# A change to a kernel

A Trainium2 kernel in raw Bass. Each change is traced through the code before it is run; then its result is given, and at the end why.

## The inputs

From the reference program:

~~~python
kernel_name = 'mk_macaron_d1_jaxref_r8_e9f776'
_drawn_inputs = setup_inputs
def setup_inputs(seed: int=0):
    np.random.seed(seed)
    _w = jnp.asarray
    def _L0_attn_setup():
        import jax, jax.numpy as jnp
        import numpy as np
        DILATION_RATE = 4
        SEGMENT_SIZE = 64
        key = jax.random.key(seed)
        x = jax.random.normal(key, (4, 1024, 128), dtype=jnp.float32)
        return {'x': x}
    _L0_attn_in = _L0_attn_setup()
    def _L0_ffn_setup():
        import jax, jax.numpy as jnp
        import numpy as np
        B, S, D, H, E, K, F = (1, 128, 128, 16, 8, 2, 512)
        def layernorm(x, g, b, eps=1e-05):
            m = x.mean(-1, keepdims=True)
            v = ((x - m) ** 2).mean(-1, keepdims=True)
            return (x - m) * jax.lax.rsqrt(v + eps) * g + b
        key = jax.random.key(seed)
        ks = jax.random.split(key, 8)
        n = lambda k, shape, sc: jax.random.normal(k, shape, dtype=jnp.float32) * sc
        return {'x': n(ks[0], (B, S, D), 1.0), 'w_qkv': n(ks[1], (D, 3 * D), D ** (-0.5)), 'w_o': n(ks[2], (D, D), D ** (-0.5)), 'g1': jnp.ones((D,), jnp.float32), 'b1': jnp.zeros((D,), jnp.float32), 'wg': n(ks[3], (D, E), D ** (-0.5)), 'w1': n(ks[4], (E, D, F), D ** (-0.5)), 'bb1': jnp.zeros((E, F), jnp.float32), 'w2': n(ks[5], (E, F, D), F ** (-0.5)), 'bb2': jnp.zeros((E, D), jnp.float32), 'g2': jnp.ones((D,), jnp.float32), 'b2': jnp.zeros((D,), jnp.float32)}
    _L0_ffn_in = _L0_ffn_setup()
    _d = {'L0_attn_x': _L0_attn_in['x'], 'L0_ffn_w_qkv': _L0_ffn_in['w_qkv'], 'L0_ffn_w_o': _L0_ffn_in['w_o'], 'L0_ffn_g1': _L0_ffn_in['g1'], 'L0_ffn_b1': _L0_ffn_in['b1'], 'L0_ffn_wg': _L0_ffn_in['wg'], 'L0_ffn_w1': _L0_ffn_in['w1'], 'L0_ffn_bb1': _L0_ffn_in['bb1'], 'L0_ffn_w2': _L0_ffn_in['w2'], 'L0_ffn_bb2': _L0_ffn_in['bb2'], 'L0_ffn_g2': _L0_ffn_in['g2'], 'L0_ffn_b2': _L0_ffn_in['b2']}
    _x0 = _d['L0_attn_x']
    _d['L0_attn_x'] = jax.random.normal(jax.random.fold_in(jax.random.key(seed), 1), (16, 256, 128), dtype=_x0.dtype)
    del _x0
    return _d
def setup_inputs(seed=0):
    import zlib
    import numpy as np
    out = dict(_drawn_inputs(seed))
    spreads = {'L0_ffn_g1': (1.0, 0.2),
     'L0_ffn_b1': (0.0, 0.1),
     'L0_ffn_bb1': (0.0, 0.303),
     'L0_ffn_bb2': (0.0, 0.1),
     'L0_ffn_g2': (1.0, 0.2),
     'L0_ffn_b2': (0.0, 0.1)}
    factors = {}
    for name, (base, spread) in spreads.items():
        noise = np.random.default_rng([zlib.crc32(name.encode()), seed]).standard_normal(out[name].shape)
        drawn = base * np.exp(spread * noise) if base else spread * noise
        out[name] = jnp.asarray(drawn.astype(out[name].dtype))
    for name, factor in factors.items():
        out[name] = (out[name] * factor).astype(out[name].dtype)
    return out
~~~

## The kernel

This version passes the check below. Parts that the changes do not touch are left out, as marked.

~~~python
from contextlib import ExitStack
import concourse.bass as bass
from concourse import mybir
ALU = mybir.AluOpType
ACT = mybir.ActivationFunctionType
AX = mybir.AxisListType
F32 = mybir.dt.float32
BF16 = mybir.dt.bfloat16
U32 = mybir.dt.uint32
I32 = mybir.dt.int32
P = 128
SEQS, S, D = 16, 256, 128
HEADS, HD = 16, 8
E, F = 8, 512
RATE = 4
PHASE = S // RATE
CHUNKS = SEQS // 2
TOK = 2 * S
TT = TOK // P
FC = F // P
GROUPS = 4
EPS = 1e-5
MASKED = -1e30
SLOT = 32
BLOCKS = S // SLOT
JOBS = 2 * CHUNKS
SET_SIZES = (2, 2, 2, 2, 2, 2, 2, 2)
SETS = len(SET_SIZES)
FIRST_JOB = tuple(sum(SET_SIZES[:s]) for s in range(SETS + 1))
SET_OF = tuple(s for s in range(SETS) for _ in range(SET_SIZES[s]))
SET_TT = max(SET_SIZES) * TT
BATCH = 3
def set_tiles(s):
    return (2 * SET_SIZES[s] * TT * P + E * (P - 1)) // P
def set_batches(s):
    return -(-set_tiles(s) // BATCH)
FIRST_TILE = tuple(sum(set_tiles(i) for i in range(s)) for s in range(SETS + 1))
FIRST_BATCH = tuple(sum(set_batches(i) for i in range(s)) for s in range(SETS + 1))
TILES = max(set_tiles(s) for s in range(SETS))
TILE_SET = tuple(s for s in range(SETS) for _ in range(set_tiles(s)))
BATCH_SET = tuple(s for s in range(SETS) for _ in range(set_batches(s)))
RING = 4
PROBS = 3
WEIGHTS = 6
KEPT = 6
DEPTH = 3
ACTS = 4
ROW = 2 * F + FC + D
LAST_TILE = FIRST_TILE[SETS - 1]
SPARE = min(10, set_tiles(SETS - 1) - WEIGHTS)
def batch_tiles(s, q):
    return range(BATCH * q, min(BATCH * q + BATCH, set_tiles(s)))
def first_slot(s):
    return SET_TT - SET_SIZES[s] * TT
PLACES = {
    "scores0": -1.927, "scores1": -1.378, "exps0": 0.322, "exps1": 0.83, "weigh0": 1.451, "weigh1": 1.679,
    "scores2": -1.076, "scores3": -0.617, "exps2": 1.342, "exps3": 1.854, "weigh2": 2.082, "weigh3": 2.444,
    "expand": -2.689, "shift": -0.093, "rows0": 2.655, "rows1": 2.849, "norm": -4.189, "norm_apply": -3.923,
    "turn": -3.515, "project1": -3.248, "spread1": -3.541, "project0": -2.856, "spread0": -1.55, "values": -1.895,
    "bias": -1.2, "residual": 1.522, "merge": 5.196, "attn_out": 5.35, "mid_norm": 5.725, "mid_norm_apply": 6.114,
    "turn_mid": 6.856, "route": 7.124, "gate": 7.191, "rank": 11.86, "scatter0": 11.876, "scatter1": 11.917,
    "scatter2": 12.578, "scatter3": 13.235, "load_tiles0": 13.754, "load_tiles": 12.816, "load_weights0": 13.277,
    "load_weights1": 13.29, "load_weights2": 13.802, "turn_tiles0": 14.681, "turn_tiles": 14.346, "first0": 14.982,
    "first1": 15.055, "first2": 15.098, "second0": 15.141, "second1": 15.277, "second2": 15.361,
    "store_tiles": 15.433, "gather0": 22.948, "gather1": 23.074, "gather2": 23.31, "gather3": 23.765,
    "combine": 24.171, "end_norm": 24.584, "end_norm_apply": 24.789, "end_add": 24.937, "store": 27.354,
    "long_norm": 25.066, "long_norm_apply": 25.299, "long_turn": 25.391, "long_scores0": 25.706,
    "long_scores1": 25.871, "long_values0": 26.626, "long_values1": 26.909, "scatter4": 13.9, "scatter5": 14.5,
}
ENGINES = {
    "PE": ("turn", "project", "bias", "values", "scores", "exps", "weigh", "rows", "merge", "attn_out", "turn_mid",
           "route", "rank", "turn_tiles", "first", "second", "long_turn", "long_scores", "long_values"),
    "ACT": ("turn", "project", "bias", "exps", "weigh", "merge", "gate", "turn_tiles", "first", "long_turn", "long_scores"),
    "DVE": ("norm", "norm_apply", "project", "values", "expand", "scores", "shift", "rows", "attn_out",
            "mid_norm", "mid_norm_apply", "turn_mid", "route", "gate", "rank", "second", "combine", "end_norm", "end_norm_apply",
            "end_add", "long_norm", "long_norm_apply", "long_values"),
    "POOL": ("exps", "residual", "norm", "mid_norm", "mid_norm_apply", "scatter", "gather", "end_norm",
             "end_norm_apply", "long_norm"),
    "SP": ("spread", "load_tiles", "load_weights", "store_tiles", "store"),
}
BY_SEQUENCE = ("scores", "exps", "weigh", "expand", "shift", "rows")
BY_SET = ("rank", "scatter", "load_tiles", "turn_tiles", "store_tiles", "first", "second", "load_weights")
def set_of(piece):
    kind, no = piece[0], piece[1] if len(piece) > 1 else 0
    if kind in BY_SET:
        return no
    return SET_OF[no // 2 if kind in BY_SEQUENCE else no + CHUNKS if kind == "store" else no]
def turn_of(piece):
    kind, no = piece[0], piece[1] if len(piece) > 1 else 0
    if kind in BY_SET:
        return 0 if kind == "rank" else piece[2]
    if kind in BY_SEQUENCE:
        return no - 2 * FIRST_JOB[set_of(piece)]
    return (no + CHUNKS if kind == "store" else no) - FIRST_JOB[set_of(piece)]
def stretch_of(s):
    return {0: 0, 1: 1, SETS - 2: 3, SETS - 1: 4}.get(s, 2)
def make_orders():
    found = []
    def put(half, name, *piece):
        found.append((half, name, piece))
    put(0, "bias", "bias")
    for n in range(2 * JOBS):
        for j in range(GROUPS):
            for kind in ("scores", "exps", "weigh"):
                put(2 * n, f"{kind}{j}", kind, n, j)
        put(2 * n, "expand", "expand", n)
        put(2 * n, "shift", "shift", n)
        for qt in range(2):
            put(2 * n, f"rows{qt}", "rows", n, qt)
    for m in range(JOBS):
        for kind in ("norm", "norm_apply", "turn", "values", "residual", "merge", "attn_out", "mid_norm",
                     "mid_norm_apply", "turn_mid", "route", "gate"):
            put(4 * m, kind, kind, m)
        for which in range(2):
            put(4 * m, f"project{which}", "project", m, which)
            put(4 * m, f"spread{which}", "spread", m, which)
    for s in range(SETS):
        at = 4 * FIRST_JOB[s + 1] - 8
        put(at, "rank", "rank", s)
        for t in range(SET_SIZES[s] * TT):
            put(at, f"scatter{t // 2}", "scatter", s, t)
        for q in range(set_batches(s)):
            step = at + q
            put(step, "load_tiles" if q else "load_tiles0", "load_tiles", s, q)
            put(step, "turn_tiles" if q else "turn_tiles0", "turn_tiles", s, q)
            for n, t in enumerate(batch_tiles(s, q)):
                if s == SETS - 1 and WEIGHTS <= t < WEIGHTS + SPARE:
                    put(at + 1 + 0.01 * (t - WEIGHTS + 1), "load_weights2", "load_weights", s, t)
                else:
                    put(step, f"load_weights{n}", "load_weights", s, t)
                for kind in ("first", "second"):
                    put(step, f"{kind}{n}", kind, s, t)
            put(step, "store_tiles", "store_tiles", s, q)
        for m in range(FIRST_JOB[s], FIRST_JOB[s + 1]):
            c = m - FIRST_JOB[s]
            done = at + set_batches(s) - 8
            for tt in range(TT):
                put(done + c, f"gather{tt}", "gather", m, tt)
            for kind in ("combine", "end_norm", "end_norm_apply", "end_add"):
                put(done + c, kind, kind, m)
            if m >= CHUNKS:
                put(done + c, "store", "store", m - CHUNKS)
            else:
                for kind in ("long_norm", "long_norm_apply", "long_turn"):
                    put(done + 2 * c, kind, kind, m)
                for b in range(2):
                    put(done + 2 * c, f"long_scores{b}", "long_scores", m, b)
                    put(done + 2 * c, f"long_values{b}", "long_values", m, b)
    def place(half, name, piece):
        return half + PLACES[name]
    orders = {}
    for engine, kinds in ENGINES.items():
        own = [f for f in found if f[2][0] in kinds]
        orders[engine] = [piece for _, _, piece in sorted(own, key=lambda f: place(*f))]
    return orders
ORDER = make_orders()
IN_RING = ("turn", "project", "bias", "values", "weigh", "rows", "merge", "attn_out", "turn_mid", "route", "rank",
           "turn_tiles", "first", "second", "long_turn", "long_scores", "long_values")
RING_NO = {p: n for n, p in enumerate(p for p in ORDER["PE"] if p[0] in IN_RING)}
QUAD_NO = {p: n for n, p in enumerate(p for p in ORDER["PE"] if p[0] in ("scores", "exps"))}
EXP_NO = {p: n for n, p in enumerate(p for p in ORDER["PE"] if p[0] == "exps")}
EXP_KINDS, GELU_KINDS = ("exps", "gate", "long_scores"), ("first",)
def table_changes():
    used = [p for p in ORDER["ACT"] if p[0] in EXP_KINDS + GELU_KINDS]
    first = [b for a, b in zip(used, used[1:]) if (a[0] in GELU_KINDS) != (b[0] in GELU_KINDS)]
    return {p: (p[0] in GELU_KINDS, no) for no, p in enumerate(first)}
NEW_TABLE = table_changes()
def build(nc, x, w_qkv, w_o, g1, b1, wg, w1, bb1, w2, bb2, g2, b2, out):
    x_phases = x.rearrange("(c q) (n h g) d -> c g n q h d", q=2, h=2, g=2)
    out_phases = out.rearrange("(c q) (n h g) d -> c g n q h d", q=2, h=2, g=2)
    parts = nc.dram_tensor("query_key_parts", [2, 2, P, TOK], F32, kind="Internal").ap()
    packed = nc.dram_tensor("expert_weights", [E * P, ROW], F32, kind="Internal").ap()
    packed_of = packed.rearrange("(e p) n -> e p n", e=E)
    sorted_h = [nc.dram_tensor(f"sorted_rows{i}", [TILES * P, D], F32, kind="Internal").ap() for i in range(DEPTH)]
    sorted_y = [nc.dram_tensor(f"sorted_outputs{i}", [TILES * P, D], F32, kind="Internal").ap() for i in range(DEPTH)]
    with ExitStack() as ctx:
        def sb(name, shape, dt=F32):
            return ctx.enter_context(nc.sbuf_tensor(name, shape, dt))
        def sem(name):
            return ctx.enter_context(nc.semaphore(name))
        def sems(name, n):
            return [sem(f"{name}{i}") for i in range(n)]
        wqkv, wo, wgate = sb("wqkv", [P, 3 * D]), sb("wo", [P, D]), sb("wgate", [P, E])
        bb1_rows, bb1_t = sb("bb1_rows", [E * FC, P]), sb("bb1_t", [P, E * FC])
        g1_row, b1_row = sb("g1_row", [P, D]), sb("b1_row", [P, D])
        g2_row, b2_row = sb("g2_row", [P, D]), sb("b2_row", [P, D])
        g2_half, b2_half = sb("g2_half", [P, D]), sb("b2_half", [P, D])
        ident, causal = sb("ident", [P, P]), sb("causal", [P, P], BF16)
        four_ident, block_mask = sb("four_ident", [P, 4, SLOT], BF16), sb("block_mask", [P, SLOT], BF16)
        head_of = sb("head_of", [P, 4])
        before_bf, ones_bf = sb("before_bf", [P, P], BF16), sb("ones_bf", [P, P], BF16)
        row_of = sb("row_of", [P, SLOT])
        expert_no, steps_of = sb("expert_no", [P, E]), sb("steps_of", [P, SET_TT])
        tile_start, tiles_before = sb("tile_start", [P, TILES]), sb("tiles_before", [P, E, E])
        zeros = sb("zeros", [P, D])
        xs = sb("xs", [P, CHUNKS * TT, D])
        xn = sb("xn", [P, 4, TT, D])
        xn_t = sb("xn_t", [P, TOK])
        qk = sb("qk", [P, 2, 2, TOK])
        q_heads = sb("q_heads", [P, 2, BLOCKS, 4, SLOT])
        q4, k4 = sb("q4", [P, GROUPS, TOK]), sb("k4", [P, 2, GROUPS, TOK])
        q4s = sb("q4s", [P, 2, GROUPS, S])
        values = sb("values", [P, 2, TT, HEADS, SLOT])
        probs = sb("probs", [P, PROBS, 4, 3 * P])
        shift_cols, shift_rows = sb("shift_cols", [P, BLOCKS, SLOT]), sb("shift_rows", [P, S])
        attn_t = sb("attn_t", [P, 2, GROUPS, S])
        denom = sb("denom", [P, 2, HEADS])
        attn, attn_feat = sb("attn", [P, TT, D]), sb("attn_feat", [P, TOK])
        stats, moments = sb("stats", [P, 4, TT, 6]), sb("moments", [P, 4, TT, 2])
        var_eps, rstd, power = sb("var_eps", [P, 4, TT]), sb("rstd", [P, 4, TT]), sb("power", [P, TT])
        h_rows = sb("h_rows", [P, KEPT, TT, D])
        h_t = attn_feat
        logits = sb("logits", [P, TT, E])
        top8, top8_at = sb("top8", [P, TT, 8]), sb("top8_at", [P, TT, 8], U32)
        top_at = sb("top_at", [P, 2, TT])
        gap, gap_exp, gate_den = sb("gap", [P, TT]), sb("gap_exp", [P, TT]), sb("gate_den", [P, TT])
        gates = sb("gates", [P, 8, 2, TT])
        chosen = sb("chosen", [P, 2, 2, SET_TT, E])
        chosen_bf = sb("chosen_bf", [P, 2, SET_TT + 1, E], BF16)
        steps, tiles_e = sb("steps", [P, E, SET_TT]), sb("tiles_e", [P, E])
        bases, base_e = sb("bases", [P, E, E]), sb("base_e", [P, E])
        places, place_of = sb("places", [P, SET_TT, E]), sb("place_of", [P, 2, SET_TT, E])
        place_f, place = sb("place_f", [P, 2, SET_TT]), sb("place", [P, DEPTH, 2 * SET_TT], U32)
        passed, expert_f = sb("passed", [1, TILES, E - 1]), sb("expert_f", [1, TILES])
        expert_at = sb("expert_at", [1, DEPTH, TILES], I32)
        tile_rows = sb("tile_rows", [P, 2, BATCH, D])
        tile_t = sb("tile_t", [P, 2, BATCH, P])
        weights = sb("weights", [P, WEIGHTS, ROW])
        act = sb("act", [P, ACTS, FC, P])
        tile_y = sb("tile_y", [P, 2, BATCH, D])
        picked = sb("picked", [P, 2, 2, TT, D])
        long_xn = sb("long_xn", [P, TT, 132])
        long_xn_t = sb("long_xn_t", [P, TOK])
        long_e = sb("long_e", [P, 2, 2, P])
        long_rec = sb("long_rec", [P, TT])
        one_in, one_out = sb("one_in", [P, 1]), sb("one_out", [P, 1])
        ps_quad = ctx.enter_context(nc.psum_tensor("ps_quad", [P, 4, 512], F32))
        ps_ring = ctx.enter_context(nc.psum_tensor("ps_ring", [P, RING, 512], F32))
        w_in, small_in, x_in = sem("w_in"), sem("small_in"), sems("x_in", CHUNKS)
        const_dve, const_pool = sem("const_dve"), sem("const_pool")
        bias_ready, halved, packed_in = sem("bias_ready"), sem("halved"), sem("packed_in")
        values_cleared = sem("values_cleared")
        zeroed = sem("zeroed")
        ring_full, ring_free = sem("ring_full"), sems("ring_free", RING)
        pair_full, pair_free = sems("pair_full", 2), sems("pair_free", 2)
        dve_done = sem("dve_done")
        xn_ready, mid_ready, h_scaled, h_ready = sem("xn_ready"), sem("mid_ready"), sem("h_scaled"), sem("h_ready")
        parts_out = sems("parts_out", 2)
        parts_in = [sems("queries_in", 2), sems("keys_in", 2)]
        expanded, shift_ready, selected = sem("expanded"), sem("shift_ready"), sem("selected")
        gap_ready, gap_exp_ready = sem("gap_ready"), sem("gap_exp_ready")
        chosen_ready, places_ready = sem("chosen_ready"), sem("places_ready")
        scattered, tiles_in, weights_in = sems("scattered", DEPTH), sems("tiles_in", 2), sems("weights_in", WEIGHTS)
        spare_in = sems("spare_in", SPARE)
        tile_y_ready, tile_y_out = sem("tile_y_ready"), sems("tile_y_out", 2)
        gathered, combined = sems("gathered", 2), sem("combined")
        last_rows_in, last_result = sems("last_rows_in", TT), sem("last_result")
        var_ready, rstd_ready = sems("var_ready", 4), sems("rstd_ready", 4)
        residual_ready, end_normed, end_scaled = sem("residual_ready"), sem("end_normed"), sem("end_scaled")
        result_ready, stored, table_set = sem("result_ready"), sem("stored"), sem("table_set")
        long_ready = sem("long_ready")
        def bank(piece):
            return ps_ring[:, RING_NO[piece] % RING, :]
        def take(pe, piece):
            n = RING_NO[piece]
            if n >= RING:
                pe.wait_ge(ring_free[n % RING], n // RING)
        def full(eng, piece):
            eng.wait_ge(ring_full, RING_NO[piece] + 1)
        def free_sem(piece):
            return ring_free[RING_NO[piece] % RING]
        def freed(eng, piece):
            eng.wait_ge(free_sem(piece), RING_NO[piece] // RING + 1)
        def pair_used(eng, piece, a):
            eng.wait_ge(pair_full[a], QUAD_NO[piece] + 1)
        def pair_emptied(eng, piece, a):
            eng.wait_ge(pair_free[a], QUAD_NO[piece] + 1)
        NORM, MID, END, LONG = range(4)
        def chunk_rows(m):
            return xs[:, TT * (m % CHUNKS):TT * (m % CHUNKS) + TT, :]
        unused = ([k4[:, :, :, :].rearrange("p a j t -> p (a j t)")[:, ROW * i:ROW * i + ROW] for i in range(3)]
                  + [values[:, :, :, :, :].rearrange("p a t h d -> p (a t h d)")[:, ROW * i:ROW * i + ROW]
                     for i in range(3)]
                  + [probs[:, :, :, :].rearrange("p a i n -> p (a i n)")[:, ROW * i:ROW * i + ROW] for i in range(3)]
                  + [q4[:, :, :].rearrange("p j t -> p (j t)")[:, 0:ROW]])
        def spare_no(k):
            return k - LAST_TILE - WEIGHTS if 0 <= k - LAST_TILE - WEIGHTS < SPARE else None
        def ring_no(k):
            return k if k < LAST_TILE + WEIGHTS else k - SPARE
        def slot_user(k):
            if spare_no(k) is not None or k < WEIGHTS:
                return None
            before = ring_no(k) - WEIGHTS
            return before if before < LAST_TILE + WEIGHTS else before + SPARE
        def weights_of(k):
            return weights[:, ring_no(k) % WEIGHTS, :] if spare_no(k) is None else unused[spare_no(k)]
        def weights_landed(k):
            if spare_no(k) is None:
                return weights_in[ring_no(k) % WEIGHTS], 16 * (ring_no(k) // WEIGHTS + 1)
            return spare_in[spare_no(k)], 16
        def tile_no(s, t):
            return FIRST_TILE[s] + t
        def batch_no(s, q):
            return FIRST_BATCH[s] + q
        def tile_of(k):
            return TILE_SET[k], k - FIRST_TILE[TILE_SET[k]]
        def batch_of(n):
            return BATCH_SET[n], n - FIRST_BATCH[BATCH_SET[n]]
        def batches_stored(s, par):
            return 16 * ((FIRST_BATCH[s + 1] + 1 - par) // 2)
        def rows_scattered(s):
            return sum(2 * 16 * TT * SET_SIZES[i] for i in range(s % DEPTH, s + 1, DEPTH))
        SMALL = 7
        PACKED = 3 + E
        CONSTANTS_POOL = 4
        CONSTANTS_DVE = 4
        block = ctx.enter_context(nc.Block())
        @block.sync
        def _(sp):
            def load_chunk(c):
                for g in range(2):
                    for q in range(2):
                        sp.dma_start(xs[PHASE * g:PHASE * g + PHASE, TT * c + 2 * q:TT * c + 2 * q + 2, :],
                                     x_phases[c, g][:, q, :, :]).then_inc(x_in[c], 16)
            load_chunk(0)
            sp.dma_start(wqkv[:, :], w_qkv).then_inc(w_in, 16)
            load_chunk(1)
            sp.dma_start(wo[:, :], w_o).then_inc(small_in, 16)
            sp.dma_start(wgate[:, :], wg).then_inc(small_in, 16)
            sp.dma_start(bb1_rows[:, :], bb1.rearrange("e (c p) -> (e c) p", p=P)).then_inc(small_in, 16)
            for row, given in ((g1_row, g1), (b1_row, b1), (g2_row, g2), (b2_row, b2)):
                sp.dma_start(row[:, :], given.rearrange("(a n) -> a n", a=1).broadcast_to([P, D])
                             ).then_inc(small_in, 16)
            def load_rows():
                for c in range(2, CHUNKS):
                    load_chunk(c)
# ... lines 337 to 350 left out
            def spread(m, which):
                rows = parts[m % 2, which]
                into = k4[:, m % 2, :, :] if which else q4
                freed(sp, ("project", m, which))
                sp.dma_start(rows, qk[:, m % 2, which, :]).then_inc(parts_out[which], 16)
# ... lines 356 to 367 left out
            def load_tiles(s, q):
                if q == 0:
                    sp.wait_ge(scattered[s % DEPTH], rows_scattered(s))
                n = batch_no(s, q)
                if n >= 2:
                    freed(sp, ("turn_tiles",) + batch_of(n - 2))
                k = len(batch_tiles(s, q))
                sp.dma_start(tile_rows[:, n % 2, 0:k, :],
                             sorted_h[s % DEPTH][BATCH * q * P:(BATCH * q + k) * P, :].rearrange("(t p) d -> p t d", p=P)
                             ).then_inc(tiles_in[n % 2], 16)
            def load_weights(s, t):
                k = tile_no(s, t)
                if t == 0:
# ... lines 381 to 391 left out
            def store_tiles(s, q):
                n = batch_no(s, q)
                sp.wait_ge(tile_y_ready, n + 1)
                k = len(batch_tiles(s, q))
                sp.dma_start(sorted_y[s % DEPTH][BATCH * q * P:(BATCH * q + k) * P, :].rearrange("(t p) d -> p t d", p=P),
                             tile_y[:, n % 2, 0:k, :]).then_inc(tile_y_out[n % 2], 16)
            def store_sequence(c, q):
                for g in range(2):
                    sp.dma_start(out_phases[c, g][:, q, :, :],
                                 chunk_rows(c)[PHASE * g:PHASE * g + PHASE, 2 * q:2 * q + 2, :]).then_inc(stored, 16)
            def store(c):
                if CHUNKS + c == JOBS - 1:
                    for h in range(2):
                        sp.wait_ge(last_result, h + 1)
                        store_sequence(c, h)
                    return
                sp.wait_ge(result_ready, CHUNKS + c + 1)
                for q in range(2):
                    store_sequence(c, q)
            pieces = {"spread": spread, "load_tiles": load_tiles, "load_weights": load_weights,
                      "store_tiles": store_tiles, "store": store}
            for kind, *at in ORDER["SP"]:
# ... lines 414 to 422 left out
            def turn(m):
                pe.wait_ge(xn_ready, m + 1)
                take(pe, ("turn", m))
                for tt in range(TT):
                    mm = pe.transpose(bank(("turn", m))[:, tt * P:(tt + 1) * P], xn[:, m % 4, tt, :], ident[:, :])
                mm.then_inc(ring_full, 1)
            def project(m, which):
                use = ("project", m, which)
                if m == 0:
                    pe.wait_ge(w_in, 16)
                freed(pe, ("turn", m))
                take(pe, use)
                pe.matmul(bank(use), wqkv[:, which * D:(which + 1) * D], xn_t[:, :], start=True, stop=True
                          ).then_inc(ring_full, 1)
            def project_values(m):
                use = ("values", m)
                take(pe, use)
                for tt in range(TT):
                    mm = pe.matmul(bank(use)[:, tt * P:(tt + 1) * P], xn_t[:, tt * P:(tt + 1) * P],
                                   wqkv[:, 2 * D:3 * D], start=True, stop=True)
                mm.then_inc(ring_full, 1)
# ... lines 444 to 510 left out
            def rows(n, qt):
                use = ("rows", n, qt)
                if qt == 0:
                    for j in range(GROUPS):
                        freed(pe, ("weigh", n, j))
                take(pe, use)
                for j in range(GROUPS):
                    mm = pe.transpose(bank(use)[:, j * P:(j + 1) * P], attn_t[:, n % 2, j, qt * P:(qt + 1) * P],
                                      ident[:, :])
                mm.then_inc(ring_full, 1)
            def merge(m):
                use = ("merge", m)
                for n in (2 * m, 2 * m + 1):
                    for qt in range(2):
                        freed(pe, ("rows", n, qt))
                take(pe, use)
                for tt in range(TT):
                    mm = pe.transpose(bank(use)[:, tt * P:(tt + 1) * P], attn[:, tt, :], ident[:, :])
                mm.then_inc(ring_full, 1)
            def attn_out(m):
                use = ("attn_out", m)
                if m == 0:
                    pe.wait_ge(small_in, 16 * SMALL)
                freed(pe, ("merge", m))
                take(pe, use)
                for tt in range(TT):
                    mm = pe.matmul(bank(use)[:, tt * P:(tt + 1) * P], attn_feat[:, tt * P:(tt + 1) * P], wo[:, :],
                                   start=True, stop=True)
                mm.then_inc(ring_full, 1)
            def turn_mid(m):
                use = ("turn_mid", m)
                pe.wait_ge(h_ready, m + 1)
                take(pe, use)
                for tt in range(TT):
                    mm = pe.transpose(bank(use)[:, tt * P:(tt + 1) * P], h_rows[:, m % KEPT, tt, :], ident[:, :])
                mm.then_inc(ring_full, 1)
            def route(m):
                use = ("route", m)
                freed(pe, ("turn_mid", m))
                take(pe, use)
                for tt in range(TT):
                    mm = pe.matmul(bank(use)[:, tt * E:(tt + 1) * E], h_t[:, tt * P:(tt + 1) * P], wgate[:, :],
                                   start=True, stop=True)
                mm.then_inc(ring_full, 1)
            def rank(s):
                use = ("rank", s)
                pe.wait_ge(chosen_ready, FIRST_JOB[s + 1])
                take(pe, use)
                pe.matmul(bank(use)[:, first_slot(s) * E:(SET_TT + 1) * E], before_bf[:, :],
                          chosen_bf[:, s % 2, first_slot(s):SET_TT + 1, :].rearrange("p t e -> p (t e)"),
                          start=True, stop=True)
                for t in range(first_slot(s), SET_TT):
                    mm = pe.matmul(bank(use)[:, (t + 1) * E:(SET_TT + 1) * E], ones_bf[:, :],
                                   chosen_bf[:, s % 2, t, :].unsqueeze(1).broadcast_to([P, SET_TT - t, E]),
                                   start=False, stop=True, skip_group_check=True)
                mm.then_inc(ring_full, 1)
            def turn_tiles(s, q):
                use, n = ("turn_tiles", s, q), batch_no(s, q)
                pe.wait_ge(tiles_in[n % 2], 16 * (n // 2 + 1))
                take(pe, use)
                for k in range(len(batch_tiles(s, q))):
                    mm = pe.transpose(bank(use)[:, k * P:(k + 1) * P], tile_rows[:, n % 2, k, :], ident[:, :])
                mm.then_inc(ring_full, 1)
            def first(s, t):
                use, k, n = ("first", s, t), tile_no(s, t), batch_no(s, t // BATCH)
                freed(pe, ("turn_tiles", s, t // BATCH))
                pe.wait_ge(*weights_landed(k))
                take(pe, use)
                for f in range(FC):
                    mm = pe.matmul(bank(use)[:, f * P:(f + 1) * P], weights_of(k)[:, f * P:(f + 1) * P],
                                   tile_t[:, n % 2, t % BATCH, :], start=True, stop=True)
                mm.then_inc(ring_full, 1)
            def second(s, t):
                use, k = ("second", s, t), tile_no(s, t)
                freed(pe, ("first", s, t))
                take(pe, use)
                for f in range(FC):
                    mm = pe.matmul(bank(use)[:, 0:D], act[:, k % ACTS, f, :],
                                   weights_of(k)[:, F + f * D:F + (f + 1) * D],
                                   start=(f == 0), stop=(f == FC - 1))
                mm.then_inc(ring_full, 1)
            def long_turn(c):
                use = ("long_turn", c)
                pe.wait_ge(long_ready, c + 1)
                take(pe, use)
                for tt in range(TT):
                    mm = pe.transpose(bank(use)[:, tt * P:(tt + 1) * P], long_xn[:, tt, 0:D], ident[:, :])
                mm.then_inc(ring_full, 1)
            def long_scores(c, b):
                use = ("long_scores", c, b)
                freed(pe, ("long_turn", c))
                take(pe, use)
                for kt in range(2):
                    both = long_xn_t[:, b * S + kt * P:b * S + (kt + 1) * P]
                    mm = pe.matmul(bank(use)[:, kt * P:(kt + 1) * P], both, both, start=True, stop=True)
                mm.then_inc(ring_full, 1)
            def long_values(c, b):
                use = ("long_values", c, b)
                freed(pe, ("long_scores", c, b))
                take(pe, use)
                for qt in range(2):
                    mm = pe.matmul(bank(use)[:, qt * S:qt * S + D + 1], long_e[:, b, qt, :],
                                   long_xn[:, 2 * b + qt, 0:D + 1], start=True, stop=True)
                mm.then_inc(ring_full, 1)
            def bias():
                pe.wait_ge(small_in, 16 * SMALL)
                take(pe, ("bias",))
                pe.transpose(bank(("bias",))[:, 0:E * FC], bb1_rows[:, :], ident[0:E * FC, 0:E * FC]
                             ).then_inc(ring_full, 1)
# ... lines 620 to 629 left out
        def _(sc):
            def turn(m):
                if m:
                    full(sc, ("values", m - 1))
                full(sc, ("turn", m))
                sc.activation(xn_t[:, :].rearrange("p (q n r) -> p q r n", q=2, r=RATE),
                              bank(("turn", m)).rearrange("p (q r n) -> p q r n", q=2, r=RATE), ACT.Copy
                              ).then_inc(free_sem(("turn", m)), 1)
            def project(m, which):
                if which:
                    if m >= 2:
                        sc.wait_ge(parts_out[which], 16 * (m - 1))
                        pair_used(sc, ("scores", 2 * m - 3, GROUPS - 1), 1)
                    full(sc, ("project", m, which))
                    sc.activation(qk[:, m % 2, which, :], bank(("project", m, which)), ACT.Copy
                                  ).then_inc(free_sem(("project", m, which)), 1)
            def exps(n, j):
                r = EXP_NO["exps", n, j]
                if r >= PROBS:
                    before = r - PROBS
                    full(sc, ("weigh", before // GROUPS, before % GROUPS))
                for a in range(2):
                    pair_used(sc, ("exps", n, j), a)
                    sc.activation(probs[:, r % PROBS, 2 * a:2 * a + 2, :], ps_quad[:, 2 * a:2 * a + 2, 0:3 * P], ACT.Exp,
                                  scale=HD ** -0.5).then_inc(pair_free[a], 1)
            def weigh(n, j):
                use = ("weigh", n, j)
                if n >= 2 and j == 0:
                    full(sc, ("rows", n - 2, 1))
                full(sc, use)
                sc.activation(attn_t[:, n % 2, j, :], bank(use)[:, 0:S], ACT.Copy).then_inc(free_sem(use), 1)
            def merge(m):
                if m:
                    full(sc, ("route", m - 1))
                full(sc, ("merge", m))
                sc.activation(attn_feat[:, :].rearrange("p (q r n) -> p q n r", q=2, r=RATE),
                              bank(("merge", m)).rearrange("p (q n r) -> p q n r", q=2, r=RATE), ACT.Copy
                              ).then_inc(free_sem(("merge", m)), 1)
            def gate(m):
                sc.wait_ge(gap_ready, m + 1)
                sc.activation(gap_exp[:, :], gap[:, :], ACT.Exp).then_inc(gap_exp_ready, 1)
            def turn_tiles(s, q):
                use, n = ("turn_tiles", s, q), batch_no(s, q)
                if n >= 2:
                    s2, q2 = batch_of(n - 2)
                    full(sc, ("first", s2, batch_tiles(s2, q2)[-1]))
                full(sc, use)
                k = len(batch_tiles(s, q))
                sc.activation(tile_t[:, n % 2, 0:k, :].rearrange("p t k -> p (t k)"), bank(use)[:, 0:k * P], ACT.Copy
                              ).then_inc(free_sem(use), 1)
            def first(s, t):
                use, k = ("first", s, t), tile_no(s, t)
                if k >= ACTS:
                    full(sc, ("second",) + tile_of(k - ACTS))
                full(sc, use)
                for f in range(FC):
                    ins = sc.activation(act[:, k % ACTS, f, :], bank(use)[:, f * P:(f + 1) * P], ACT.Gelu_apprx_tanh,
                                        bias=weights_of(k)[:, 2 * F + f:2 * F + f + 1])
                ins.then_inc(free_sem(use), 1)
            def long_turn(c):
                if c:
                    full(sc, ("long_scores", c - 1, 1))
                full(sc, ("long_turn", c))
                sc.activation(long_xn_t[:, :], bank(("long_turn", c)), ACT.Copy).then_inc(free_sem(("long_turn", c)), 1)
            def long_scores(c, b):
                use = ("long_scores", c, b)
                if c:
                    full(sc, ("long_values", c - 1, b))
                full(sc, use)
                pairs = bank(use)[:, 0:S].rearrange("p (k q) -> p k q", k=2)
                for r in range(2):
                    at = slice(PHASE * r, PHASE * r + PHASE)
                    ins = sc.activation(long_e[at, b, :, at], pairs[at, :, at], ACT.Exp, scale=D ** -0.5)
                ins.then_inc(free_sem(use), 1)
            def bias():
                sc.wait_ge(small_in, 16 * SMALL)
                sc.activation(g2_half[:, :], g2_row[:, :], ACT.Copy, scale=0.5)
                sc.activation(b2_half[:, :], b2_row[:, :], ACT.Copy, scale=0.5).then_inc(halved, 1)
                full(sc, ("bias",))
                sc.activation(bb1_t[:, :], bank(("bias",))[:, 0:E * FC], ACT.Copy).then_inc(free_sem(("bias",)), 1)
                freed(sc, ("bias",))
                sc.sem_inc(bias_ready, 1)
            sc.wait_ge(const_pool, 1)
            def change_table(piece):
                if piece in NEW_TABLE:
                    gelu, no = NEW_TABLE[piece]
                    if no:
                        sc.wait_ge(table_set, no)
                    if gelu:
                        sc.activation(one_out[:, :], one_in[:, :], ACT.Gelu_apprx_tanh).then_inc(table_set, 1)
                    else:
                        sc.activation(one_out[:, :], one_in[:, :], ACT.Exp).then_inc(table_set, 1)
            pieces = {"turn": turn, "project": project, "bias": bias, "exps": exps, "weigh": weigh, "merge": merge, "gate": gate,
# ... lines 723 to 728 left out
        def _(dve):
            count = [0]
            def step(ins):
                count[0] += 1
                ins.then_inc(dve_done, 1)
            def settle():
                dve.wait_ge(dve_done, count[0])
            def statistics(which, rows_of):
                for tt in range(TT):
                    ins = dve.bn_stats(stats[:, which, tt, :], rows_of(tt))
                step(ins)
                settle()
                for tt in range(TT):
                    ins = dve.bn_aggr(moments[:, which, tt, :], stats[:, which, tt, :])
                step(ins)
                settle()
                dve.tensor_scalar(var_eps[:, which, :], moments[:, which, :, 1], EPS, None, ALU.add
                                  ).then_inc(var_ready[which], 1)
            def normalise(which, n, to, rows_of):
                dve.wait_ge(rstd_ready[which], n + 1)
                for tt in range(TT):
                    ins = dve.tensor_scalar(to(tt), rows_of(tt), moments[:, which, tt, 0:1],
                                            rstd[:, which, tt:tt + 1], ALU.subtract, ALU.mult)
                return ins
            def norm(m):
                rows = chunk_rows(m)
                if m < CHUNKS:
                    dve.wait_ge(x_in[m], 64)
                else:
                    freed(dve, ("long_values", m - CHUNKS, 1))
                statistics(NORM, lambda tt: rows[:, tt, :])
            def norm_apply(m):
                rows = chunk_rows(m)
                if m >= 4:
                    dve.wait_ge(h_ready, m - 3)
                normalise(NORM, m, lambda tt: xn[:, m % 4, tt, :], lambda tt: rows[:, tt, :]).then_inc(xn_ready, 1)
            def project(m, which):
                if not which:
                    if m >= 2:
                        dve.wait_ge(parts_out[which], 16 * (m - 1))
                    full(dve, ("project", m, which))
                    dve.tensor_copy(qk[:, m % 2, which, :], bank(("project", m, which))
                                    ).then_inc(free_sem(("project", m, which)), 1)
            def project_values(m):
                use = ("values", m)
                if m == 0:
                    dve.wait_ge(values_cleared, 2)
                if m >= 2:
                    full(dve, ("weigh", 2 * m - 3, GROUPS - 1))
                full(dve, use)
                dve.tensor_copy(values[:, m % 2, :, :, 0:HD],
                                bank(use).rearrange("p (t h d) -> p t h d", t=TT, h=HEADS)).then_inc(free_sem(use), 1)
            def expand(n):
                m, at = n // 2, n % 2 * S
                if n == 0:
                    dve.wait_ge(const_dve, 3)
                freed(dve, ("project", m, 0))
                if n >= 2:
                    pair_used(dve, ("scores", n - 2, GROUPS - 1), 1)
                for h in range(4):
                    ins = dve.tensor_scalar(q_heads[:, n % 2, :, h, :],
                                            qk[:, m % 2, 0, at:at + S].rearrange("p (b q) -> p b q", b=BLOCKS),
                                            head_of[:, h:h + 1], None, ALU.mult)
                ins.then_inc(expanded, 1)
            def scores(n, i):
                late, soon = BLOCKS - 1 - i, i
                split = SLOT * (late + 1)
                for a in range(2):
                    groups = slice(2 * a, 2 * a + 2)
                    pair_used(dve, ("scores", n, i), a)
                    dve.tensor_reduce(shift_cols[:, late, groups], ps_quad[:, groups, 0:split], AX.X, ALU.max)
                    dve.tensor_reduce(shift_cols[:, soon, groups], ps_quad[:, groups, split:9 * SLOT], AX.X, ALU.max
                                      ).then_inc(pair_free[a], 1)
            def shift(n):
# ... lines 803 to 813 left out
            def rows(n, qt):
                use, tt = ("rows", n, qt), 2 * (n % 2) + qt
                if n >= 2 and n % 2 == 0 and qt == 0:
                    full(dve, ("merge", n // 2 - 1))
                full(dve, use)
                heads = bank(use).rearrange("p (h c) -> p h c", h=HEADS)
                step(dve.reciprocal(denom[:, qt, :], heads[:, :, HD]))
                settle()
                dve.tensor_tensor(attn[:, tt, :].rearrange("p (h d) -> p h d", h=HEADS), heads[:, :, 0:HD],
                                  denom[:, qt, :].unsqueeze(2).broadcast_to([P, HEADS, HD]), ALU.mult
                                  ).then_inc(free_sem(use), 1)
            def attn_out(m):
                use = ("attn_out", m)
                full(dve, use)
                dve.tensor_tensor(xn[:, m % 4, :, :], bank(use).rearrange("p (t d) -> p t d", t=TT),
                                  xn[:, m % 4, :, :], ALU.add).then_inc(free_sem(use), 1)
            def mid_norm(m):
                freed(dve, ("attn_out", m))
                statistics(MID, lambda tt: xn[:, m % 4, tt, :])
            def mid_norm_apply(m):
                normalise(MID, m, lambda tt: xn[:, m % 4, tt, :], lambda tt: xn[:, m % 4, tt, :]).then_inc(mid_ready, 1)
            def turn_mid(m):
                use = ("turn_mid", m)
                full(dve, ("attn_out", m))
                full(dve, use)
                dve.tensor_copy(h_t[:, :], bank(use)).then_inc(free_sem(use), 1)
            def route(m):
# ... lines 841 to 845 left out
                for tt in range(TT):
                    ins = dve.max(top8[:, tt, :], logits[:, tt, :])
                step(ins)
                settle()
# ... lines 850 to 910 left out
            def second(s, t):
                use, k, n = ("second", s, t), tile_no(s, t), batch_no(s, t // BATCH)
                if n >= 2 and t % BATCH == 0:
                    dve.wait_ge(tile_y_out[n % 2], 16 * (n // 2))
                full(dve, use)
                dve.tensor_tensor(tile_y[:, n % 2, t % BATCH, :], bank(use)[:, 0:D],
                                  weights_of(k)[:, 2 * F + FC:ROW], ALU.add).then_inc(free_sem(use), 1)
                if t == batch_tiles(s, t // BATCH)[-1]:
                    freed(dve, use)
                    dve.sem_inc(tile_y_ready, 1)
# ... lines 921 to 946 left out
            def scale_centred(m):
                rows = picked[:, m % 2, 0, :, :]
                for tt in range(TT):
                    ins = dve.scalar_tensor_tensor(out=rows[:, tt, :], in0=rows[:, tt, :], scalar=moments[:, END, tt, 0:1],
                                                   in1=g2_half[:, :], op0=ALU.subtract, op1=ALU.mult)
                step(ins)
            def add_scaled(m):
                rows = picked[:, m % 2, 0, :, :]
                dve.wait_ge(residual_ready, m + 1)
                settle()
                dve.wait_ge(rstd_ready[END], m + 1)
                for tt in range(TT):
                    out_rows = chunk_rows(m)[:, tt, :]
                    ins = dve.scalar_tensor_tensor(out=out_rows, in0=rows[:, tt, :], scalar=rstd[:, END, tt:tt + 1],
                                                   in1=out_rows, op0=ALU.mult, op1=ALU.add)
                ins.then_inc(result_ready, 1)
# ... lines 963 to 990 left out
            def end_norm(m):
                if m == JOBS - 1:
                    return
                rows = picked[:, m % 2, 0, :, :]
                dve.wait_ge(combined, m + 1)
                statistics(END, lambda tt: rows[:, tt, :])
            def end_norm_apply(m):
                if m == JOBS - 1:
                    return
                if m == JOBS - 2:
                    return scale_centred(m)
                rows = picked[:, m % 2, 0, :, :]
                normalise(END, m, lambda tt: rows[:, tt, :], lambda tt: rows[:, tt, :]).then_inc(end_normed, 1)
            def end_add(m):
                if m == JOBS - 1:
                    return finish_last()
                if m == JOBS - 2:
                    return add_scaled(m)
                dve.wait_ge(residual_ready, m + 1)
                dve.wait_ge(end_scaled, m + 1)
                dve.tensor_tensor(chunk_rows(m), chunk_rows(m), picked[:, m % 2, 0, :, :], ALU.add
                                  ).then_inc(result_ready, 1)
            def long_norm(c):
                rows = chunk_rows(c)
                dve.wait_ge(result_ready, c + 1)
                statistics(LONG, lambda tt: rows[:, tt, :])
            def long_norm_apply(c):
                rows = chunk_rows(c)
                normalise(LONG, c, lambda tt: long_xn[:, tt, 0:D], lambda tt: rows[:, tt, :]).then_inc(long_ready, 1)
# ... lines 1020 to 1034 left out
            def constants():
                dve.wait_ge(const_pool, CONSTANTS_POOL)
                dve.tensor_reduce(row_of[:, :], ident[:, :].rearrange("p (a r) -> p r a", r=SLOT), AX.X, ALU.add
                                  ).then_inc(const_dve, 1)
                for j in range(GROUPS):
                    at = slice(SLOT * j, SLOT * j + SLOT)
                    dve.tensor_copy(block_mask[at, :], causal[at, at])
                dve.wait_ge(const_dve, 2)
                dve.tensor_copy(four_ident[:, :, :], row_of[:, :].unsqueeze(1).broadcast_to([P, 4, SLOT]))
                dve.tensor_reduce(head_of[:, :], row_of[:, :].rearrange("p (h d) -> p h d", d=HD), AX.X, ALU.add
                                  ).then_inc(const_dve, 1)
            def strips():
                for par in range(2):
                    for j in range(GROUPS):
                        dve.tensor_scalar(k4[:, par, j, :], row_of[:, j:j + 1].broadcast_to([P, TOK]), -1.0, None,
                                          ALU.mult)
                dve.memset(long_xn[:, :, D:D + 1], float(RATE))
                dve.memset(long_e[:, :, :, :], 0.0)
                dve.memset(chosen_bf[:, :, SET_TT, :], 0.0).then_inc(const_dve, 1)
# ... lines 1054 to 1067 left out
        def _(pool):
            def exps(n, j):
                r = EXP_NO["exps", n, j]
                for a in range(2):
                    pair_emptied(pool, ("exps", n, j), a)
                    both = probs[:, r % PROBS, 2 * a:2 * a + 2, 0:2 * P].rearrange("p i (b q) -> p i b q", b=2)
                    pool.affine_select(out=both, in_=both, compare_op=ALU.is_ge, fill=0.0, base=0,
                                       pattern=[[0, 2], [0, 2], [1, P]], channel_multiplier=-1).then_inc(selected, 1)
            def powers(which, n):
                pool.wait_ge(var_ready[which], n + 1)
                pool.tensor_tensor(rstd[:, which, :], var_eps[:, which, :], power[:, :], ALU.pow
                                   ).then_inc(rstd_ready[which], 1)
            def norm(m):
                powers(NORM, m)
            def mid_norm(m):
                powers(MID, m)
            def end_norm(m):
                powers(END, m)
            def long_norm(c):
                powers(LONG, c)
            def residual(m):
                if m == 0:
                    pool.wait_ge(halved, 1)
                pool.wait_ge(xn_ready, m + 1)
                pool.tensor_tensor(chunk_rows(m), chunk_rows(m), b2_half[:, :].unsqueeze(1).broadcast_to([P, TT, D]),
                                   ALU.add).then_inc(residual_ready, 1)
            def mid_norm_apply(m):
                if m >= KEPT:
                    pool.wait_ge(combined, m - KEPT + 1)
                if m == 0:
                    pool.wait_ge(small_in, 16 * SMALL)
                pool.wait_ge(mid_ready, m + 1)
                pool.tensor_tensor(xn[:, m % 4, :, :], xn[:, m % 4, :, :],
                                   g1_row[:, :].unsqueeze(1).broadcast_to([P, TT, D]), ALU.mult).then_inc(h_scaled, 1)
                pool.wait_ge(h_scaled, m + 1)
                pool.tensor_tensor(h_rows[:, m % KEPT, :, :], xn[:, m % 4, :, :],
                                   b1_row[:, :].unsqueeze(1).broadcast_to([P, TT, D]), ALU.add).then_inc(h_ready, 1)
# ... lines 1105 to 1118 left out
            def gather(m, tt):
                s = SET_OF[m]
                slot = first_slot(s) + (m - FIRST_JOB[s]) * TT + tt
                if tt == 0:
                    for par in range(2):
                        pool.wait_ge(tile_y_out[par], batches_stored(s, par))
                    if m >= 2:
                        pool.wait_ge(result_ready, m - 1)
                landed = last_rows_in[tt] if m == JOBS - 1 else gathered[m % 2]
                for n in range(2):
                    pool.indirect_dma_start(
# ... lines 1130 to 1132 left out
            def end_norm_apply(m):
                if m >= JOBS - 2:
                    return
                pool.wait_ge(end_normed, m + 1)
                pool.tensor_tensor(picked[:, m % 2, 0, :, :], picked[:, m % 2, 0, :, :],
                                   g2_half[:, :].unsqueeze(1).broadcast_to([P, TT, D]), ALU.mult
                                   ).then_inc(end_scaled, 1)
# ... lines 1140 to 1163 left out
            def clear_values():
                pool.memset(values[:, :, :, :, :], 0.0).then_inc(values_cleared, 1)
                pool.wait_ge(values_cleared, 1)
                pool.memset(values[:, :, :, :, HD:HD + 1], 1.0).then_inc(values_cleared, 1)
# ... lines 1168 to 1175 left out
_INS = ['L0_attn_x', 'L0_ffn_w_qkv', 'L0_ffn_w_o', 'L0_ffn_g1', 'L0_ffn_b1', 'L0_ffn_wg', 'L0_ffn_w1',
        'L0_ffn_bb1', 'L0_ffn_w2', 'L0_ffn_bb2', 'L0_ffn_g2', 'L0_ffn_b2']
def kernel(**inputs):
# ... lines 1179 to 1184 left out
    for name in _INS:
        a = _np.ascontiguousarray(inputs[name])
        arrays[f"in_{name}"] = a
        args.append(nc.dram_tensor(f"in_{name}", a.shape, _mybir.dt.from_np(a.dtype), kind="ExternalInput").ap())
    out = nc.dram_tensor("out_rows", [SEQS, S, D], _mybir.dt.float32, kind="ExternalOutput").ap()
# ... lines 1190 to 1193 left out
~~~

## The check

Each version is built for the chip and then run in the instruction-level simulator with its race detector on. The run must end, and the outputs must be finite and agree with the reference within bounds. A version can fail by a data race, a semaphore race, a deadlock, NaN or inf, wrong values, a read of memory that it has not written, or a refusal by the build. The simulator fills memory that was never written with NaN and refuses most reads of bytes that still belong to an earlier tile.

## Change 1, to the kernel above

~~~diff
--- before.py
+++ after.py
@@ -24,7 +24,7 @@
 SLOT = 32
 BLOCKS = S // SLOT
 JOBS = 2 * CHUNKS
-SET_SIZES = (2, 2, 2, 2, 2, 2, 2, 2)
+SET_SIZES = (1, 2, 2, 2, 2, 2, 2, 2, 1)
 SETS = len(SET_SIZES)
 FIRST_JOB = tuple(sum(SET_SIZES[:s]) for s in range(SETS + 1))
 SET_OF = tuple(s for s in range(SETS) for _ in range(SET_SIZES[s]))
~~~

### Trace

1. The single hunk alters `SET_SIZES` from eight twos to `(1, 2, 2, 2, 2, 2, 2, 2, 1)`. Through it change `SETS`, `FIRST_JOB`, `SET_OF`, `FIRST_TILE`, `FIRST_BATCH`, `LAST_TILE`, `SPARE`, every place in `make_orders`, the parities of `tile_rows`, `tile_t` and `tile_y`, the weight slots, and the semaphore counts built on them.

2. Numbers. The sizes sum to 1 + 14 + 1 = 16 = `JOBS`. `SETS` = 9 and `FIRST_JOB` = 0, 1, 3, 5, 7, 9, 11, 13, 15, 16. `set_tiles` is 2040 // 128 = 15 for size 1 and 3064 // 128 = 23 for size 2. Batches are 5 and 8. `FIRST_BATCH` = 0, 5, 13, 21, 29, 37, 45, 53, 61, 66. `TILES` stays 23 and `SET_TT` stays 8, so no tensor grows.

3. Spare weights: is `unused` still long enough? `LAST_TILE` = 176 and `SPARE` = min(10, 15 - 6) = 9. Tiles 182 to 190 take entries 0 to 8 of ten, and `spare_in` has nine semaphores. That is in bounds.

4. Does a one-job set index its slots correctly? `first_slot(0)` = 8 - 4 = 4. `rank` on PE covers columns 32 to 71 with the start matmul, and its later matmuls begin at (t+1)*8 for t = 4..7, all inside that range. `gather` uses slots 4 to 7. `rows_scattered(0)` = 2*16*4 = 128, and `rows_scattered(8)` sums sets 2, 5 and 8 to 640. The DVE part of `rank` and the body of `scatter` are left out, so their slot ranges stay open.

5. Order at the start. Set 0 has `at` = 4*1 - 8 = -4. Its `rank` sits at 7.86, after `gate` of job 0 at 7.191. Its batches take steps -4 to 0. Set 1 has `at` = 4 and takes steps 4 to 11; set 2 has `at` = 12. The batches of these sets do not mix.

6. Order in the middle. `at` rises by 8 per two-job set, and each such set has 8 batches. Set 6 has `at` = 4*13 - 8 = 44 and steps 44 to 51. Set 7 has `at` = 4*15 - 8 = 52 and steps 52 to 59. They are adjacent without overlap.

7. Order at the end. Set 8 has `at` = 4*16 - 8 = 56, with steps 56 to 60. Set 7 is still at steps 56 to 59 with q = 4 to 7. Do their loads change places? `load_tiles(7,4)` is at 56 + 12.816 = 68.816. `load_tiles(8,0)` uses `load_tiles0`: 56 + 13.754 = 69.754. `load_tiles(7,5)` is at 69.816, `load_tiles(7,6)` at 70.816 and `load_tiles(7,7)` at 71.816. SP therefore meets batch 61 before batches 58, 59 and 60.

8. What does SP wait for at batch 61? The line is `freed(sp, ("turn_tiles",) + batch_of(n - 2))` with n = 61, so batch 59, which is `turn_tiles(7,6)`. On PE that piece is at 58 + 14.346 = 72.346, and it begins with `pe.wait_ge(tiles_in[n % 2], 16 * (n // 2 + 1))`: `tiles_in[1]` at 480. Parity 1 receives 16 per odd batch. Batches 1 to 57 give 29*16 = 464. The missing 16 come from batch 59, whose load stands behind the blocked SP wait, or from batch 61, which is the blocked load itself. SP and PE wait on each other.

9. Could the `freed` count be met by another piece? `freed` asks for `RING_NO // RING + 1` on one ring semaphore. `take` makes each use of a bank wait for the previous use's release, and PE runs its pieces in list order, so the count needs `turn_tiles(7,6)` itself to be evacuated. No other piece supplies it.

10. PE reaches a block of its own as well. `turn_tiles(8,0)` is at 70.681, ahead of `turn_tiles(7,5)` at 71.346, and wants `tiles_in[1]` at 16*31 = 496. That needs batches 59 and 61 both landed, while SP cannot issue either. The cycle closes from both sides.

11. Weights. `load_weights(8,0)` is at 69.277, before `load_tiles(8,0)`. Tile 176 reuses the slot of tile 170, which is set 7, t = 17, and that tile's own load comes at 57 + 13.802 = 70.802. The wait in `load_weights` is left out; a wait for tile 170's use would stop SP still sooner, with the same result.

12. Gathers of jobs 14 and 15 both fall at `done + c` = 53 and interleave on the Pool queue. This comes later than the block and does not matter first.

13. Weighing: sizes, bounds and early sets hold where printed. The last one-job set advances only 4 steps while its predecessor needs 8, so batch order no longer follows batch numbers. The block of steps 8 to 10 holds on every schedule. The unseen slot code for a partial set is a lesser risk of an earlier NaN or unwritten read. The forecast is a hang near the end of the run.

Verdict before the run: it deadlocks (chance of passing: 3 in 100).

### Result

The version deadlocked.

~~~text
DeadlockException: Deadlock detected!
simulate(): machine quiescent with 5 timeline(s) still parked — deadlock:
  Core 0: SP waits for ACT, ACT waits for PE, PE waits for SP.
  Core 0: SP is stuck at I-3107 (TensorLoad, kernel.py:389): ring_free1 (Sem119) is 190 and must be >= 197. ACT I-14833 (Activation, kernel.py:686) would add 1, but comes 16 instructions after I-14814, where ACT is stuck; 14 more instructions would add to it.
  Core 0: ACT is stuck at I-14814 (EventSemaphore, just before kernel.py:678): ring_full (Sem117) is 758 and must be >= 792. PE I-11873 (Matmult, kernel.py:572) would add 1, but comes 3 instructions after I-11870, where PE is stuck; 59 more instructions would add to it.
  Core 0: PE is stuck at I-11870 (EventSemaphore, just before kernel.py:572): tiles_in1 (Sem148) is 464 and must be >= 496. SP I-3154 (DMACopy, kernel.py:375) would add 16, but comes 17 instructions after I-3107, where SP is stuck; 3 more instructions would add to it.
  Core 0: PL is stuck at I-20693 (EventSemaphore, just before kernel.py:1129): tile_y_out0 (Sem165) is 448 and must be >= 496. SP I-3250 (DMACopy, kernel.py:396) would add 16, but comes 50 instructions after I-3107, where SP is stuck; 4 more instructions would add to it.
  Core 0: DVE is stuck at I-18928 (EventSemaphore, just before kernel.py:916): tile_y_out1 (Sem166) is 432 and must be >= 448. SP I-3151 (DMACopy, kernel.py:396) would add 16, but comes 15 instructions after I-3107, where SP is stuck; 5 more instructions would add to it.
~~~

## Trying a fix

Steps 7, 10 and 11 found it: set 8 starts at 56 inside set 7's steps 52 to 59. PE needs `tiles_in1` at 496, has 464. SP stands earlier, likely in `load_weights(8, 0)` for tile 170, with `ring_free1` at 190 of 197. Batches need starts in set order.

~~~diff
--- before.py
+++ after.py
@@ -117,14 +117,15 @@
     for s in range(SETS):
         at = 4 * FIRST_JOB[s + 1] - 8
+        begin = max(at, begin + set_batches(s - 1)) if s else at
         put(at, "rank", "rank", s)
         for t in range(SET_SIZES[s] * TT):
             put(at, f"scatter{t // 2}", "scatter", s, t)
         for q in range(set_batches(s)):
-            step = at + q
+            step = begin + q
             put(step, "load_tiles" if q else "load_tiles0", "load_tiles", s, q)
             put(step, "turn_tiles" if q else "turn_tiles0", "turn_tiles", s, q)
             for n, t in enumerate(batch_tiles(s, q)):
                 if s == SETS - 1 and WEIGHTS <= t < WEIGHTS + SPARE:
-                    put(at + 1 + 0.01 * (t - WEIGHTS + 1), "load_weights2", "load_weights", s, t)
+                    put(begin + 1 + 0.01 * (t - WEIGHTS + 1), "load_weights2", "load_weights", s, t)
                 else:
                     put(step, f"load_weights{n}", "load_weights", s, t)
@@ -134,5 +135,5 @@
         for m in range(FIRST_JOB[s], FIRST_JOB[s + 1]):
             c = m - FIRST_JOB[s]
-            done = at + set_batches(s) - 8
+            done = begin + set_batches(s) - 8
             for tt in range(TT):
                 put(done + c, f"gather{tt}", "gather", m, tt)
~~~

Only set 8 moves, from 56 to 60. `load_tiles(8, 0)` comes at 73.754, after `load_tiles(7, 7)` at 71.816, and `load_weights(8, 0)` at 73.277, after tile 170's `second` at 72.361. Job 15 gathers from 79.948, after the last `store_tiles` at 79.433. `rank` keeps its place. No tensor, tile number or batch number changes. Left-out slot code for one-job sets and the spare waits remain the risk, but `first_slot` suggests that partial sets were provided for. Chance of passing: 84 in 100.

The patched version passed the check.

The patched version passed, so the order by `begin` cures the block; it was not run on a chip. The four edited lines ran only together, so the moves of the spare loads and of `done` are not proven singly. Set 8's batches give up their early places among set 7's; the set sizes stay. The wait in `load_weights` is left out, so that SP stopped for tile 170's slot is inferred; the count 197 on `ring_free1` fits, since it belongs to ring number 785, which is `second(7, 17)`, the last use of tile 170.

## Why change 1 failed

Each engine's list is sorted by place, while slots and semaphore counts go by global batch and tile number, so batches have to be issued in number order. Before the change each set came 8 steps after the previous one and had 8 batches, which kept that order. The waits are in the program itself, and the Trainium skill's page "Debugging Trainium Hangs" lists unsatisfiable semaphore waits as a cause of hangs, so a chip would hang too (not run).

The trace in hindsight. The forecast was right. Steps 7 and 10 decided it: batch 61 comes ahead of set 7's last three batches, and PE stops on the count that step 10 gives.

Step 8 puts the SP stop at batch 61, "which is the blocked load itself"; SP stopped earlier, at a TensorLoad on `ring_free1`, 17 instructions before the next `tiles_in1` load. The reported cycle also runs through ACT, which the step leaves out: in `turn_tiles(8, 0)` ACT waits for `ring_full` at 792, which is `first(7, 20)`, a piece that PE reaches only after its own stop. Step 11 foresaw that from a left-out wait, marked as such. Step 1's "every place in `make_orders`" is false: pieces placed by `2 * n` or `4 * m` do not move.

The first result left open the unseen slot code of a partial set; the patched version, with the same sizes, passed the check with it. The interleaved gathers of step 12 are gone there, as set 8's `done` becomes 57.

To carry over. When set sizes become uneven and the issue order is computed from job numbers while slots and semaphore counts follow batch numbers, compare each set's start step with the previous set's start plus its batch count, the last set above all.
